# Layer-norm statistics scheduled earlier, with the rsqrt factor work batched over several tile groups

A Trainium2 kernel in raw Bass, reviewed for correctness before it was run.

## The reference

~~~python
import numpy as np
import jax
import jax.numpy as jnp
def _softmax(x, axis=-1):
    return jax.nn.softmax(x, axis=axis)
def _gelu(x):
    return jax.nn.gelu(x, approximate=True)
def _silu(x):
    return jax.nn.silu(x)
def _sigmoid(x):
    return jax.nn.sigmoid(x)
def _layernorm(x, axis=-1, eps=1e-05):
    m = jnp.mean(x, axis=axis, keepdims=True)
    v = jnp.var(x, axis=axis, keepdims=True)
    return (x - m) / jnp.sqrt(v + eps)
def _scatter_add(tgt, idx, src, axis=0):
    return tgt.at[idx].add(src)
def _segment_sum(src, seg, n):
    return jax.ops.segment_sum(src, seg, n)
kernel_name = 'mk_prb_d1_jaxref_r8_fd708a'
def setup_inputs(seed: int=0):
    np.random.seed(seed)
    _w = jnp.asarray
    def _L0_attn_setup():
        import jax, jax.numpy as jnp
        import numpy as np
        N_HEADS = 16
        LOCAL_WINDOW = 64
        ROPE_BASE = 10000.0
        def _rotate_half(x):
            x1 = x[..., 0::2]
            x2 = x[..., 1::2]
            return jnp.stack((-x2, x1), axis=-1).reshape(x.shape)
        def _rope_cache(T, hd, dtype):
            half = hd // 2
            inv_freq = 1.0 / ROPE_BASE ** (jnp.arange(half, dtype=dtype) / half)
            t = jnp.arange(T, dtype=dtype)
            freqs = t[:, None] * inv_freq[None, :]
            cos = jnp.repeat(jnp.cos(freqs), 2, axis=-1)
            sin = jnp.repeat(jnp.sin(freqs), 2, axis=-1)
            return (cos, sin)
        key = jax.random.key(seed)
        k1, k2, k3, k4 = jax.random.split(key, 4)
        B, T, C = (2, 256, 128)
        x = jax.random.normal(k1, (B, T, C), dtype=jnp.float32)
        Wqkv = jax.random.normal(k2, (3 * C, C), dtype=jnp.float32) * 0.02
        Wproj = jax.random.normal(k3, (C, C), dtype=jnp.float32) * 0.02
        bproj = jax.random.normal(k4, (C,), dtype=jnp.float32) * 0.02
        return {'x': x, 'Wqkv': Wqkv, 'Wproj': Wproj, 'bproj': bproj}
    _L0_attn_in = _L0_attn_setup()
    def _L0_ffn_setup():
        import jax, jax.numpy as jnp
        import numpy as np
        NUM_EXPERTS = 8
        TOP_K = 2
        D = 128
        H = 4 * D
        B, S = (4, 256)
        key = jax.random.key(seed)
        ks = jax.random.split(key, 8)
        s = 0.02
        return {'x': jax.random.normal(ks[0], (B, S, D), dtype=jnp.float32), 'gate_w': jax.random.normal(ks[1], (NUM_EXPERTS, D), dtype=jnp.float32) * s, 'gate_b': jnp.zeros((NUM_EXPERTS,), dtype=jnp.float32), 'w1': jax.random.normal(ks[2], (NUM_EXPERTS, D, H), dtype=jnp.float32) * s, 'b1': jnp.zeros((NUM_EXPERTS, H), dtype=jnp.float32), 'w2': jax.random.normal(ks[3], (NUM_EXPERTS, H, D), dtype=jnp.float32) * s, 'b2': jnp.zeros((NUM_EXPERTS, D), dtype=jnp.float32)}
    _L0_ffn_in = _L0_ffn_setup()
    _d = {'L0_attn_x': _L0_attn_in['x'], 'L0_attn_Wqkv': _L0_attn_in['Wqkv'], 'L0_attn_Wproj': _L0_attn_in['Wproj'], 'L0_attn_bproj': _L0_attn_in['bproj'], 'L0_ffn_gate_w': _L0_ffn_in['gate_w'], 'L0_ffn_gate_b': _L0_ffn_in['gate_b'], 'L0_ffn_w1': _L0_ffn_in['w1'], 'L0_ffn_b1': _L0_ffn_in['b1'], 'L0_ffn_w2': _L0_ffn_in['w2'], 'L0_ffn_b2': _L0_ffn_in['b2']}
    _x0 = _d['L0_attn_x']
    _d['L0_attn_x'] = jax.random.normal(jax.random.fold_in(jax.random.key(seed), 1), (32, 256, 128), dtype=_x0.dtype)
    del _x0
    return _d
def reference(L0_attn_x, L0_attn_Wqkv, L0_attn_Wproj, L0_attn_bproj, L0_ffn_gate_w, L0_ffn_gate_b, L0_ffn_w1, L0_ffn_b1, L0_ffn_w2, L0_ffn_b2):
    def _L0_attn_ref(x, Wqkv, Wproj, bproj):
        import jax, jax.numpy as jnp
        import numpy as np
        N_HEADS = 16
        LOCAL_WINDOW = 64
        ROPE_BASE = 10000.0
        def _rotate_half(x):
            x1 = x[..., 0::2]
            x2 = x[..., 1::2]
            return jnp.stack((-x2, x1), axis=-1).reshape(x.shape)
        def _rope_cache(T, hd, dtype):
            half = hd // 2
            inv_freq = 1.0 / ROPE_BASE ** (jnp.arange(half, dtype=dtype) / half)
            t = jnp.arange(T, dtype=dtype)
            freqs = t[:, None] * inv_freq[None, :]
            cos = jnp.repeat(jnp.cos(freqs), 2, axis=-1)
            sin = jnp.repeat(jnp.sin(freqs), 2, axis=-1)
            return (cos, sin)
        B, T, C = x.shape
        H = N_HEADS
        hd = C // H
        qkv = (x @ Wqkv.T).reshape(B, T, 3, H, hd).transpose(2, 0, 3, 1, 4)
        q, k, v = (qkv[0], qkv[1], qkv[2])
        cos, sin = _rope_cache(T, hd, x.dtype)
        cos = cos[None, None]
        sin = sin[None, None]
        q = q * cos + _rotate_half(q) * sin
        k = k * cos + _rotate_half(k) * sin
        scale = 1.0 / jnp.sqrt(jnp.asarray(hd, dtype=x.dtype))
        scores = jnp.einsum('bhqd,bhkd->bhqk', q, k) * scale
        i = jnp.arange(T)[:, None]
        j = jnp.arange(T)[None, :]
        allow = (j <= i) & (jnp.abs(i - j) <= LOCAL_WINDOW)
        scores = jnp.where(allow[None, None], scores, jnp.asarray(-jnp.inf, dtype=x.dtype))
        attn = jax.nn.softmax(scores, axis=-1)
        y = jnp.einsum('bhqk,bhkd->bhqd', attn, v)
        y = y.transpose(0, 2, 1, 3).reshape(B, T, C)
        return y @ Wproj.T + bproj
    def _L0_ffn_ref(x, gate_w, gate_b, w1, b1, w2, b2):
        import jax, jax.numpy as jnp
        import numpy as np
        NUM_EXPERTS = 8
        TOP_K = 2
        D = 128
        H = 4 * D
        B, S = (4, 256)
        orig_shape = x.shape
        xf = x.reshape(-1, orig_shape[-1])
        gates = xf @ gate_w.T + gate_b
        weights, indices = jax.lax.top_k(gates, TOP_K)
        weights = jax.nn.softmax(weights, axis=-1)
        out = jnp.zeros_like(xf)
        for e in range(NUM_EXPERTS):
            w_e = jnp.sum(weights * (indices == e), axis=-1, keepdims=True)
            h = jax.nn.gelu(xf @ w1[e] + b1[e], approximate=False)
            out = out + w_e * (h @ w2[e] + b2[e])
        return out.reshape(orig_shape)
    x = L0_attn_x
    xn = _layernorm(x, axis=-1)
    x = x + _L0_attn_ref(xn, L0_attn_Wqkv, L0_attn_Wproj, L0_attn_bproj) + _L0_ffn_ref(xn, L0_ffn_gate_w, L0_ffn_gate_b, L0_ffn_w1, L0_ffn_b1, L0_ffn_w2, L0_ffn_b2)
    return x
_drawn_inputs = setup_inputs
def setup_inputs(seed=0):
    import zlib
    import numpy as np
    out = dict(_drawn_inputs(seed))
    spreads = {'L0_ffn_gate_b': (0.0, 0.1), 'L0_ffn_b1': (0.0, 0.48), 'L0_ffn_b2': (0.0, 0.1)}
    factors = {'L0_attn_Wqkv': 6.39, 'L0_attn_Wproj': 6.27, 'L0_attn_bproj': 2.773}
    for name, (base, spread) in spreads.items():
        noise = np.random.default_rng([zlib.crc32(name.encode()), seed]).standard_normal(out[name].shape)
        drawn = base * np.exp(spread * noise) if base else spread * noise
        out[name] = jnp.asarray(drawn.astype(out[name].dtype))
    for name, factor in factors.items():
        out[name] = (out[name] * factor).astype(out[name].dtype)
    return out
~~~

## The kernel before

This version passed the check below.

Parts that the change does not touch are left out, as marked.

~~~python
import concourse.bass as bass
from concourse import mybir
from contextlib import ExitStack
NT = 64
NP = 32
NU = 4 * NP
NE = 8
SL = 256
NS = 64 + 7
CUT = 26
NW = 4
NV = 2
NQ = 4
GR = (0,) + tuple(range(4, NT + 1, 6))
BT = (0, 2) + tuple(range(4, NT + 1, 3))
NG = len(GR) - 1
NB = len(BT) - 1
W = 132
ROW0 = 2 + NS * SL
NF = 16
AHEAD = 10
FIRST = -22
ROUTE = 18
SPREAD = (1.0, 1.7, 2.6, 2.1)
def schedule():
    order = [("warm", 16), ("clear",)]
    order += [("stats", 0, p) for p in range(2)] + [("norm", 0), ("turn", 0), ("xt", 0), ("turn", 1), ("xt", 1)]
    order += [("stats", 1, p) for p in range(3)] + [("norm", 1), ("vg", 0), ("vput", 0), ("vstore", 0), ("vg", 1),
                                                    ("vput", 1), ("vstore", 1)]
    order += [("stats", 2, p) for p in range(3)] + [("norm", 2)]
    first = ((), (), (), (("yT", -7),))
    middle = ((("add", 20), ("out", -4), ("mput", 4), ("residual", -8)), (("hi", 19), ("mget", 3)),
              (("norm_y", -6), ("rest", 18), ("expand", 2)), (("rope", 21), ("mid", 17)))
    late = ((("turn_qk", 20), ("lo", 16)), (("turn_o", -5), ("msplit", 7), ("write", 15)),
            (("qk", 22), ("turn_y", -6)), (("load", 13), ("vload", 5), ("proj", -7), ("turn_m", 5)))
    def norm_first(q):
        i, k = divmod(q - FIRST, 4)
        for n, what in ((2 * i + 2, ("", "xt", "vput", "")[k]), (2 * i + 3, ("", "", "", "xt")[k]),
                        (2 * i + 1, ("vput", "", "", "")[k])):
            if what and 2 <= n < NB:
                order.append((what, n))
    def norm_middle(q):
        if q == ROUTE + 5 or q == ROUTE + 6:
            order.append(("route", q - ROUTE - 1))
    def norm_late(q):
        i, k = divmod(q - FIRST, 4)
        for n, what in ((2 * i + 2, ("turn", "vg", "vstore", "")[k]), (2 * i + 3, ("", "", "turn", "vg")[k]),
                        (2 * i + 1, ("vstore", "", "", "")[k])):
            if what and 2 <= n < NB:
                order.append((what, n))
        for g in range(3, NG):
            d = FIRST + 4 * (g - 1) - q
            if 6 <= d <= 8:
                order.append(("stats", g, 8 - d))
            if d == 6:
                order.append(("norm", g))
        for g in range(2, NG):
            d = FIRST + 4 * (g - 1) - q
            order.extend(("apply", g, j) for j, at in enumerate((4, 3, 2, 2, 1, 0)) if d == at)
        if q == FIRST + 3:
            order.append(("ones",))
        if q - FIRST in (4, 5, 6):
            order.append(("bias", q - FIRST - 4))
        if q == ROUTE + 4 or q == ROUTE + 5:
            order.append(("count", q - ROUTE - 4))
        if ROUTE <= q < ROUTE + 4 or ROUTE + 7 <= q < ROUTE + 10:
            order.append(("route", q - ROUTE - (q > ROUTE + 3)))
        if q == ROUTE + 9:
            order.append(("clear_ends",))
    def put(stages, q):
        order.extend((what, (q + d) // 4) for what, d in stages[q % 4] if 0 <= (q + d) // 4 < NP)
    def pieces(k):
        return [k] if 0 <= k < 10 else [n for n in (2 * k - 10, 2 * k - 9) if n < NP] if k >= 10 else []
    moved, due = 0, 0.0
    routed = ROUTE + 10
    for q in range(FIRST, NU + 12):
        if q == 4 * CUT + 1:
            order.append(("up", 0))
            for i in range(NS):
                if i + 3 < NS:
                    order.extend([("eload", i + 3), ("wload", i + 3)])
                if i + 2 < NS:
                    order.append(("etr", i + 2))
                if i + 1 < NS:
                    order.append(("up", i + 1))
                order.append(("down", i))
        norm_first(q)
        put(first, q)
        if 0 <= q < NU:
            order.append(("scoresT", q))
        if 0 <= q - 1 < NU:
            order.append(("pv", q - 1))
        norm_middle(q)
        put(middle, q)
        if q < -AHEAD and (q - FIRST) % 2:
            order.append(("warm", 3))
        if 0 <= q + AHEAD < NU:
            order.append(("scores", q + AHEAD))
        put(late, q)
        norm_late(q)
        if q == 4 * CUT - 4:
            for i in range(3):
                order.extend([("eload", i), ("wload", i)])
        if q == 4 * CUT:
            order.extend([("etr", 0), ("etr", 1)])
        due += SPREAD[q % 4] if q >= routed else 0
        while moved < 2 * NT and moved < due:
            order.append(("scatter", moved // 2, moved % 2, q + AHEAD + 1))
            moved += 1
        k = q - (4 * CUT + 2)
        for n in pieces(k):
            order.append(("fetch", n))
        for n in pieces(k - 3):
            order.append(("combine", n))
            if (CUT + n) % NP < CUT:
                order.append(("store", (CUT + n) % NP))
        if (q - 8) % 4 == 0 and CUT <= (q - 8) // 4 < NP:
            order.append(("store", (q - 8) // 4))
    return order
def attention_moe_kernel(nc, x, wqkv, wproj, bproj, gate_w, gate_b, w1, b1, w2, b2, cf, cb, out):
    f32 = mybir.dt.float32
    bf16 = mybir.dt.bfloat16
    i32 = mybir.dt.int32
    ALU = mybir.AluOpType
    ACT = mybir.ActivationFunctionType
    AX = mybir.AxisListType
    P = 128
    F = 512
    NEG = -3.0e38
    EPS = 1e-5
    SCALE = 8.0 ** -0.5
    ORDER = schedule()
    SC0, ST0 = 4 * CUT + 1 + AHEAD, 4 * CUT + 1
    Dst = [nc.dram_tensor(f"stack_{i}", (2, 6, P, 256), bf16).ap() for i in range(3)]
    Vd = nc.dram_tensor("values", (NT * P, P), f32).ap()
    Md = nc.dram_tensor("maxima", (2, 3 * 32, P), bf16).ap()
    Xs = nc.dram_tensor("slots_x", (NS * SL, W), f32).ap()
    b1t = nc.dram_tensor("bias_1", (NE, P, 4), f32).ap()
    Ys = nc.dram_tensor("chosen_y", (ROW0 + 2 * NT * 128, P), f32).ap()
    ctx = ExitStack()
    with ctx:
        def sb(name, shape, dt=f32):
            return ctx.enter_context(nc.sbuf_tensor(name, shape, dt))
# ... lines 144 to 178 left out
        QK = sb("QK", [P, NQ, 2, 8 * 256], bf16)
        V = sb("V", [P, NV, 3, 8, 48])
# ... lines 181 to 186 left out
        PT = sb("PT", [P, 2, 1024])
# ... lines 188 to 202 left out
        G = sb("G", [P, NT * NE])
# ... lines 204 to 229 left out
        ps = ctx.enter_context(nc.psum_tensor("ps", [P, 8, 512], f32))
        def semaphore(name):
            return ctx.enter_context(nc.semaphore(name))
        d_i, d_q, d_c, d_cb, d_k, d_z = (semaphore(n) for n in ("d_i", "d_q", "d_c", "d_cb", "d_k", "d_z"))
        d_vs = [semaphore(f"d_vs{i}") for i in range(2)]
        d_vl = [semaphore(f"d_vl{i}") for i in range(NV)]
        d_b, d_bt, e_bt, a_bt, v_wv = (semaphore(n) for n in ("d_b", "d_bt", "e_bias", "a_bias", "v_wv"))
        d_x = [semaphore(f"d_x{g}") for g in range(NG)]
        d_sc = [semaphore(f"d_sc{i}") for i in range(2)]
        d_w = [semaphore(f"d_w{i}") for i in range(3)]
        d_r = [semaphore(f"d_r{i}") for i in range(NQ)]
        d_m = [semaphore(f"d_m{i}") for i in range(2)]
        d_v = [semaphore(f"d_v{i}") for i in range(2)]
        d_e = [semaphore(f"d_e{i}") for i in range(4)]
        d_ew = [semaphore(f"d_ew{i}") for i in range(NW)]
        d_ey = [semaphore(f"d_ey{i}") for i in range(4)]
        d_g = [semaphore(f"d_g{i}") for i in range(NF)]
        d_o, d_one = semaphore("d_o"), semaphore("d_one")
        e_xt, e_vg, e_rt, e_qk, e_qt, e_sc, e_mt, e_st = (semaphore("e_" + n) for n in (
            "xt", "values", "route", "qk", "qkT", "scores", "maxT", "scoresT"))
        e_pv, e_ot, e_yt, e_pr, e_xs, e_up, e_dn = (semaphore("e_" + n) for n in (
            "pv", "outT", "yT", "proj", "slotT", "up", "down"))
        v_init, v_bst, v_stat, v_nrm, v_xn, v_gate, v_rt, v_rs = (semaphore("v_" + n) for n in (
            "init", "bnstats", "stat", "norm", "xn", "gate", "route", "slots"))
        v_rb, v_rc, v_rr, v_mx, v_ms, v_rd, v_ys, v_att = (semaphore("v_" + n) for n in (
            "rope_b", "rope", "rest", "max", "msplit", "recip", "y", "attention"))
        v_xs, v_to, v_wt, v_y, v_row, v_cmb, v_end = (semaphore("v_" + n) for n in (
            "slotT", "slot_row", "slot_weight", "expert", "row", "combine", "last_slot"))
        a_xn, a_xt, a_px, a_vp, a_ve, a_hi, a_mid, a_mt = (semaphore("a_" + n) for n in (
            "xn", "xnT", "gate_exp", "values", "spread", "hi", "mid", "maxT"))
        a_exp, a_os, a_yt, a_gel = (semaphore("a_" + n) for n in ("exp", "out", "yT", "gelu"))
        p_init, p_cb, p_nrm, p_xn, p_lo, p_b, p_cmb = (semaphore("p_" + n) for n in (
            "init", "const", "norm", "xn", "lo", "bias", "combine"))
        block = ctx.enter_context(nc.Block())
        LOADS_Q = 4 * 16
        LOADS_C = 16
        LOADS_K = 2 * 16
        ROUTED_POS, ROUTED_TE = 26, 34
        PNRM = 14
        ON_POOL, ON_ACT = (0, 3, 4), (1, 2, 5)
        xv = x.rearrange("(t p) c -> p t c", p=P)
        unused = Xs[64 * SL:, :].rearrange("(p j) c -> p (j c)", p=P).rearrange("p (n f) -> p n f", n=NS - 64)
        slots = Xs.rearrange("(n p j) c -> n p (j c)", p=P, j=2)
        yv = Ys[ROW0:, :].rearrange("(t p a) c -> p t a c", p=P, a=2)
        ov_ = out.rearrange("(t p) c -> p t c", p=P)
        def xn_ready(u):
            if u < GR[2]:
                return v_xn, u + 1
            g, j = divmod(u - GR[2], 6)
            return (p_xn, 3 * g + ON_POOL.index(j) + 1) if j in ON_POOL else (a_xn, 3 * g + ON_ACT.index(j) + 1)
        def bank(n):
            return (7, 4)[n] if n < 2 else 6 - n % 2
        def batch(u):
            return u // 2 if u < 4 else (u - 4) // 3 + 2
        def v3(t):
            return t[:].rearrange("p (t e) -> p t e", e=NE)
        def b64(ap):
            return ap.unsqueeze(1).broadcast_to((P, NT, NE))
        def b8(ap):
            return ap.unsqueeze(2).broadcast_to((P, NT, NE))
        def qk_rows(i, g, n, s, hh, c0, w):
            return QK[64 * g:64 * g + n, s, i, hh * 256 + c0:hh * 256 + c0 + w]
        @block.sync
        def _(e):
            for g in range(NG):
                e.dma_start(xr[:, GR[g]:GR[g + 1], :], xv[:, GR[g]:GR[g + 1], :]).then_inc(d_x[g], 16)
            for what, *a in ORDER:
                if what == "ones":
                    e.wait_ge(p_cb, 1)
                    for n in range(NQ):
                        for g in range(2):
                            e.dma_start(QK[64 * g + 48:64 * g + 51, n, 1, :].rearrange("p (r c) -> p r c", c=P),
                                        onesb[0:3, :].unsqueeze(1).broadcast_to((3, 16, P))).then_inc(d_one, 16)
                elif what == "vstore":
                    n = a[0]
                    u0, m = BT[n], BT[n + 1] - BT[n]
                    e.wait_ge(a_vp, n + 1)
                    e.dma_start(Vd.rearrange("(t p) c -> p t c", p=P)[:, u0:u0 + m, :],
                                Vt[:, n % 2, 0:m * P].rearrange("p (t c) -> p t c", c=P)).then_inc(d_vs[n % 2], 16)
                elif what == "vload":
                    b = a[0]
                    for n in range(NB):
# ... lines 312 to 318 left out
                    e.dma_start(Vc[:, b % NV, 1, :], Vd[r0 + 64:r0 + 192, :]).then_inc(d_vl[b % NV], 16)
                elif what == "bias" and a[0] == 2:
                    e.wait_ge(a_bt, 1)
                    e.dma_start(b1t.rearrange("e p c -> p e c"), b1s[:]).then_inc(d_bt, 16)
# ... lines 323 to 402 left out
        def _(e):
            b4, b5, b6, b7 = [], [], [], []
            for what, *a in ORDER:
# ... lines 406 to 409 left out
                elif what == "turn":
                    n = a[0]
                    B = bank(n)
# ... lines 413 to 420 left out
                elif what == "vg":
                    n = a[0]
                    B = bank(n)
# ... lines 424 to 435 left out
                    elif B == 6:
                        b6 = emptied
                    else:
                        b7 = emptied
                elif what == "bias" and a[0] == 0:
                    e.wait_ge(d_i, 16)
                    e.wait_ge(d_b, 16)
# ... lines 443 to 448 left out
                elif what == "count":
                    e.wait_ge(p_cb, 1)
                    e.wait_ge(v_rt, 13)
                    for sem, v in b6:
                        e.wait_ge(sem, v)
                    e.matmul(ps[:, 6, :], onesb if a[0] else upper, Mb[:], start=True, stop=True,
                             skip_group_check=True).then_inc(e_rt, 1)
                    b6 = [(v_rt, 18 if a[0] else 14)]
                elif what == "qk":
                    b = a[0]
# ... lines 459 to 479 left out
                elif what == "scores":
# ... lines 481 to 488 left out
                    for blk in range(2):
                        for g in range(2):
                            r, q0 = 64 * g, 64 * blk
                            e.matmul(ps[q0:q0 + 64, g, :].rearrange("p (h k) -> p h k", h=4), unit[r:r + 64, 0:64],
                                     (win0 if t + blk == 0 else win)[r:r + 64, :].unsqueeze(1).broadcast_to((64, 4, P)),
                                     start=True, stop=False, skip_group_check=True)
                    for h4 in range(4):
                        hh = 2 * h4 + c
                        for q0, w0, m in ((0, 0, 64), (64, 0, 64)) if t == 0 else ((128, 64, 64), (192, 128, 64)):
                            for g in range(2):
                                k = e.matmul(ps[q0 % P:q0 % P + m, g, h4 * P:(h4 + 1) * P],
# ... lines 500 to 509 left out
                elif what == "scoresT":
# ... lines 511 to 513 left out
                    if a[0]:
                        e.wait_ge(a_exp, a[0])
                    else:
                        e.wait_ge(d_one, 32 * NQ)
                    if a[0] == ST0:
                        e.wait_ge(a_gel, 4 * NS)
                    for blk in range(2) if t == 0 else (None,):
                        for g in range(2):
                            r = 64 * g
                            o = ps[:, 2 + g, :].rearrange("p (h a q) -> p h a q", h=4, a=2)
                            if blk is None:
                                e.matmul(o, win[r:r + 64, :],
                                         unit[r:r + 64, 0:64].unsqueeze(1).unsqueeze(1).broadcast_to((64, 4, 2, 64)),
                                         start=True, stop=False, skip_group_check=True)
                            else:
                                e.matmul(o[:, :, blk, :], (win if blk else win0)[r:r + 64, :],
                                         unit[r:r + 64, 0:64].unsqueeze(1).broadcast_to((64, 4, 64)),
                                         start=blk == 0, stop=False, skip_group_check=True)
                    for h4 in range(4):
                        hh = 2 * h4 + c
                        for q0, w0, m in ((0, 0, P),) if t == 0 else ((128, 64, 64), (192, 128, 64)):
                            for g in range(2):
                                k = e.matmul(ps[:, 2 + g, h4 * P + q0 % P:h4 * P + q0 % P + m],
# ... lines 537 to 539 left out
                elif what == "pv":
# ... lines 541 to 546 left out
                    for g in range(2):
                        for q0, w, n in ((0, 0, P),) if t == 0 else ((0, 1, 64), (64, 2, 64)):
                            for j in range(4):
                                o0 = t * 256 + g * P + q0
# ... lines 551 to 592 left out
                elif what == "up":
# ... lines 594 to 597 left out
                    if i < 2:
                        e.wait_ge(*((v_mx, SC0) if s == 0 else (a_exp, ST0)))
                    for c in range(4):
                        if i >= 2 and c % 2 == 0:
                            e.wait_ge(a_gel, 4 * (i - 2) + c + 2)
                        k = e.matmul(ps[:, 2 * s + c // 2, (c % 2) * SL:(c % 2 + 1) * SL], w1b[:, i % NW, c * P:(c + 1) * P],
# ... lines 604 to 606 left out
                elif what == "down":
# ... lines 608 to 610 left out
                    e.wait_ge(a_gel, 4 * i + 4)
                    for sem, v in (b5 if s else b4):
                        e.wait_ge(sem, v)
                    for j in range(2):
                        for c in range(4):
                            k = e.matmul(ps[:, bk, j * P:(j + 1) * P], hb[:, s, c, j * P:(j + 1) * P],
                                         w2b[:, i % NW, c * P:(c + 1) * P], start=c == 0, stop=c == 3,
                                         skip_group_check=True)
                    k.then_inc(e_dn, 1)
                    if s:
                        b5 = [(v_y, 3 * i + 1)]
                    else:
                        b4 = [(v_y, 3 * i + 1)]
        @block.vector
        def _(e):
            nrm = 0
            e.memset(zer[:], 0.0).then_inc(v_init, 1)
            for what, *a in ORDER:
                if what == "stats":
                    g = a[0]
                    e.wait_ge(d_x[g], 16)
                    u0 = GR[g] + 2 * a[1]
                    for u in range(u0, u0 + 2):
                        if u >= 4:
                            e.wait_ge(v_stat, u - 3)
                        e.bn_stats(bst[:, u % 4, :], xr[:, u, :]).then_inc(v_bst, 1)
                    for u in range(u0, u0 + 2):
                        e.wait_ge(v_bst, u + 1)
                        e.bn_aggr(mv[:, u, :], bst[:, u % 4, :]).then_inc(v_stat, 1)
                elif what == "norm":
                    g = a[0]
                    u0, u1 = GR[g], GR[g + 1]
                    y, a_, b_ = nw[:, 0, u0:u1], nw[:, 1, u0:u1], rs[:, u0:u1]
                    e.wait_ge(v_stat, u1)
                    e.tensor_scalar(a_, mv[:, u0:u1, 1], EPS, None, ALU.add).then_inc(v_nrm, 1)
                    nrm += 1
                    e.wait_ge(v_nrm, nrm)
                    e.tensor_scalar(y.bitcast(i32), a_.bitcast(i32), 1, None, ALU.logical_shift_right).then_inc(v_nrm, 1)
                    nrm += 1
                    e.wait_ge(v_nrm, nrm)
                    e.tensor_scalar(b_.bitcast(i32), y.bitcast(i32), -1.0, float(0x5f3759df), ALU.mult,
                                    ALU.add).then_inc(v_nrm, 1)
                    nrm += 1
                    if g >= 2:
                        continue
                    for _ in range(3):
                        e.wait_ge(v_nrm, nrm)
                        e.scalar_tensor_tensor(out=y, in0=b_, scalar=-0.5, in1=b_, op0=ALU.mult,
                                               op1=ALU.mult).then_inc(v_nrm, 1)
                        e.wait_ge(v_nrm, nrm + 1)
                        e.tensor_tensor(y, y, a_, ALU.mult).then_inc(v_nrm, 1)
                        e.wait_ge(v_nrm, nrm + 2)
                        e.scalar_tensor_tensor(out=b_, in0=y, scalar=1.5, in1=b_, op0=ALU.add,
                                               op1=ALU.mult).then_inc(v_nrm, 1)
                        nrm += 3
                    e.wait_ge(v_nrm, nrm)
                    for u in range(u0, u1):
                        e.tensor_scalar(xn[:, u, 0:P], xr[:, u, :], mv[:, u, 0:1], rs[:, u:u + 1], ALU.subtract,
                                        ALU.mult).then_inc(v_xn, 1)
                    if g:
                        continue
                    e.wait_ge(d_q, LOADS_Q)
                    e.tensor_copy(wv_s[:, :, 0:16], wv_f.rearrange("p (n c) -> p n c", c=16)).then_inc(v_wv, 1)
                    e.tensor_copy(wv_s[:, :, 16], gw_s[:]).then_inc(v_wv, 1)
                elif what == "vput":
                    n = a[0]
                    u0, u1 = BT[n], BT[n + 1]
                    e.wait_ge(e_vg, n + 1)
                    e.tensor_tensor(G[:, u0 * NE:u1 * NE].rearrange("p (t e) -> p t e", e=NE),
                                    ps[:, bank(n), 0:(u1 - u0) * 136].rearrange("p (t e c) -> p t e c", c=17, e=NE)[
                                        :, :, :, 16], gb_s[:].unsqueeze(1).broadcast_to((P, u1 - u0, NE)),
                                    ALU.add).then_inc(v_gate, 1)
                elif what == "route":
# ... lines 684 to 743 left out
                    elif part == 6:
# ... lines 745 to 758 left out
                        e.wait_ge(v_end, 1)
                        e.tensor_scalar(c8[:, 1, :], c8[:, 1, :], 0.0, None, ALU.max).then_inc(v_end, 1)
                        e.wait_ge(v_end, 2)
                        e.tensor_copy(ends[:], c8[:, 1, :]).then_inc(v_end, 1)
                    elif part == 7:
# ... lines 764 to 770 left out
                        e.tensor_tensor(v3(t1), v3(t1), b64(c8[:, 0, :]), ALU.add).then_inc(v_rs, 1)
                        for n, oh in enumerate((oh1, oh2)):
                            e.wait_ge(v_rs, 2 + 2 * n)
                            e.tensor_tensor(t2[:], t1[:], oh[:], ALU.mult).then_inc(v_rs, 1)
# ... lines 775 to 777 left out
                        e.tensor_copy(pos[:], pof[:]).then_inc(v_rt, 1)
                    else:
                        e.tensor_scalar(te[:, 0, :], starts, c8[:, 4, 0:1], None, ALU.is_ge).then_inc(v_rt, 1)
                        for ex in range(1, NE - 1):
# ... lines 782 to 814 left out
                elif what == "scores":
                    b, t, c = a[0] // 4, a[0] // 2 % 2, a[0] % 2
                    e.wait_ge(e_sc, a[0] + 1)
                    if a[0] % 4 == 0 and b >= 2:
                        e.wait_ge(v_ms, 4 * (b - 2) + 2)
                    mo = mx[:, b % 2, :].rearrange("p (g h c t) -> p g h c t", g=2, h=4, c=2)
                    e.tensor_reduce(mo[:, :, :, c, t], ps[:, 0:2, :].rearrange("p g (h k) -> p g h k", k=P), AX.X,
                                    ALU.max, negate=True).then_inc(v_mx, 1)
                elif what == "msplit":
                    b = a[0]
# ... lines 825 to 854 left out
                elif what == "etr":
# ... lines 856 to 869 left out
                    if i >= 4:
                        e.wait_ge(d_ey[i % 4], 32 * (i // 4))
                    e.tensor_tensor(to[:, i % 4, :], eq[:, i % 2, 0, :], spare[:, i, :], ALU.max).then_inc(v_to, 1)
                    e.tensor_tensor(wt[:, i % 4, :], eq[:, i % 2, 1, :], r[:, :, P + 3], ALU.add).then_inc(v_wt, 1)
                elif what == "down":
# ... lines 875 to 881 left out
                                    b2b[:, i % NW, :].unsqueeze(1).broadcast_to((P, 2, P)), ALU.add).then_inc(v_y, 1)
                    e.wait_ge(v_y, 3 * i + 1)
                    e.wait_ge(v_wt, i + 1)
                    e.wait_ge(v_to, 3 * i + 3)
                    for j in range(2):
                        e.tensor_scalar(yb[:, i % 4, j, :], yb[:, i % 4, j, :], wt[:, i % 4, j:j + 1], None,
                                        ALU.mult).then_inc(v_y, 1)
                elif what == "combine":
                    b = (CUT + a[0]) % NP
                    e.wait_ge(p_cmb, a[0] + 1)
                    if b < CUT:
                        e.wait_ge(v_att, b + 1)
                    e.tensor_tensor(xr[:, 2 * b:2 * b + 2, :], xr[:, 2 * b:2 * b + 2, :], gy[:, a[0] % NF, :, 0, :],
                                    ALU.add).then_inc(v_cmb, 1)
        @block.scalar
        def _(e):
            e.dma_start(cf_s[:, 0:128], cf[:, 0:128]).then_inc(d_i, 16)
            e.dma_start(wq_s[:], wqkv[:, 0:256]).then_inc(d_q, 16)
            e.dma_start(wv_f, wqkv[:, 256:384]).then_inc(d_q, 16)
            e.dma_start(gw_s[:], gate_w).then_inc(d_q, 16)
            e.dma_start(gb_s[:], gate_b.partition_broadcast(P)).then_inc(d_q, 16)
            e.dma_start(cb_f, cb).then_inc(d_cb, 16)
            e.dma_start(cf_s[:, 128:], cf[:, 128:]).then_inc(d_c, 16)
            for o, i in ((wp_s[:], wproj), (bp_s[:], bproj.partition_broadcast(P))):
                e.dma_start(o, i).then_inc(d_k, 16)
            e.dma_start(b1r, b1).then_inc(d_b, 16)
            e.wait_ge(v_init, 1)
            e.activation(PT[:, 0, 0:8], zer[:, 0:8], ACT.Exp)
            for what, *a in ORDER:
                if what == "apply" and a[1] in ON_ACT:
                    g, u = a[0], GR[a[0]] + a[1]
                    e.wait_ge(p_nrm, PNRM * (g - 1))
                    e.activation(xn[:, u, 0:P], xr[:, u, :], ACT.Identity, bias=nb[:, u:u + 1],
                                 scale=rs[:, u:u + 1]).then_inc(a_xn, 1)
                elif what == "xt":
                    n = a[0]
                    e.wait_ge(e_xt, n + 1)
                    e.activation(xnT[:, BT[n] * P:BT[n + 1] * P], ps[:, bank(n), 0:(BT[n + 1] - BT[n]) * P],
                                 ACT.Copy).then_inc(a_xt, 1)
                elif what == "vput":
                    n = a[0]
                    m = BT[n + 1] - BT[n]
                    e.wait_ge(v_gate, n + 1)
                    if n >= 2:
                        e.wait_ge(d_vs[n % 2], 16 * (n // 2))
                    e.activation(Vt[:, n % 2, 0:m * P].rearrange("p (n c) -> p n c", c=16),
                                 ps[:, bank(n), 0:m * 136].rearrange("p (n c) -> p n c", c=17)[:, :, 0:16],
                                 ACT.Copy).then_inc(a_vp, 1)
                elif what == "expand":
                    b = a[0]
                    e.wait_ge(d_vl[b % NV], 32 * (b // NV + 1))
                    if b >= NV:
                        e.wait_ge(e_pv, 4 * (b - NV) + 4)
                    else:
                        e.wait_ge(p_init, 2)
                    e.activation(V[:, b % NV, :, :, :].rearrange("p w n (a s) -> p (w n) a s", s=16)[:, :, 0:3:2, 0:8],
                                 Vc[:, b % NV, :, :].rearrange("p w (n a s) -> p (w n) a s", a=2, s=8),
                                 ACT.Copy).then_inc(a_ve, 1)
                elif what == "bias" and a[0] == 1:
                    e.wait_ge(e_bt, 1)
                    e.activation(b1s[:].rearrange("p e c -> p c e"), ps[:, 4, 0:32].rearrange("p (c e) -> p c e", e=NE),
                                 ACT.Copy).then_inc(a_bt, 1)
                elif what == "route" and a[0] == 3:
                    e.wait_ge(v_rt, 12)
                    e.activation(pe_[:], pe_[:], ACT.Exp).then_inc(a_px, 1)
# ... lines 947 to 988 left out
                    e.wait_ge(e_pv, 4 * b + 4)
                    if b:
                        e.wait_ge(e_ot, b)
                    e.activation(Os[:], ps[:, 4, :], ACT.Copy).then_inc(a_os, 1)
                elif what == "yT":
                    b = a[0]
                    e.wait_ge(e_yt, b + 1)
                    if b:
                        e.wait_ge(e_pr, b)
                    e.activation(yT[:], ps[:, 7, 0:256], ACT.Copy).then_inc(a_yt, 1)
                elif what == "up":
                    i = a[0]
                    s = i % 2
                    if i >= 2:
                        e.wait_ge(e_dn, i - 1)
                    for c in range(4):
                        e.wait_ge(e_up, 2 * i + c // 2 + 1)
                        e.activation(hb[:, s, c, :], ps[:, 2 * s + c // 2, (c % 2) * SL:(c % 2 + 1) * SL], ACT.Gelu,
                                     bias=b1b[:, i % NW, c:c + 1]).then_inc(a_gel, 1)
        @block.gpsimd
        def _(e):
            e.memset(V[:].rearrange("p a w n s -> p (a w n s)"), 0.0).then_inc(p_init, 1)
            e.wait_ge(p_init, 1)
            e.memset(V[:].rearrange("p a w n (c s) -> p (a w n) c s", s=16)[:, :, 0:3:2, 8:9], 1.0).then_inc(p_init, 1)
            e.wait_ge(p_init, 2)
            e.memset(ones8[:], 1.0).then_inc(p_init, 1)
            e.wait_ge(d_cb, 16)
            e.tensor_copy(cb_s[:], cb_f).then_inc(p_cb, 1)
            for what, *a in ORDER:
                if what == "norm" and a[0] >= 2:
                    g = a[0]
                    u0, u1 = GR[g], GR[g + 1]
                    y, a_, b_ = nw[:, 0, u0:u1], nw[:, 1, u0:u1], rs[:, u0:u1]
                    n1, n2 = nb[:, u0:u1], mv[:, u0:u1, 0]
                    k = PNRM * (g - 2)
                    e.wait_ge(v_nrm, 24 + 3 * (g - 1))
                    for _ in range(3):
                        e.tensor_tensor(y, b_, b_, ALU.mult).then_inc(p_nrm, 1)
                        e.wait_ge(p_nrm, k + 1)
                        e.tensor_tensor(y, y, a_, ALU.mult).then_inc(p_nrm, 1)
                        e.wait_ge(p_nrm, k + 2)
                        e.tensor_scalar(y, y, -0.5, 1.5, ALU.mult, ALU.add).then_inc(p_nrm, 1)
                        e.wait_ge(p_nrm, k + 3)
                        e.tensor_tensor(b_, b_, y, ALU.mult).then_inc(p_nrm, 1)
                        k += 4
                        e.wait_ge(p_nrm, k)
                    e.tensor_tensor(n1, n2, b_, ALU.mult).then_inc(p_nrm, 1)
                    e.wait_ge(p_nrm, k + 1)
                    e.tensor_scalar(n1, n1, -1.0, 0.0, ALU.mult, ALU.add).then_inc(p_nrm, 1)
                elif what == "apply" and a[1] in ON_POOL:
                    g, u = a[0], GR[a[0]] + a[1]
                    e.wait_ge(p_nrm, PNRM * (g - 1))
                    e.tensor_scalar(xn[:, u, 0:P], xr[:, u, :], mv[:, u, 0:1], rs[:, u:u + 1], ALU.subtract,
                                    ALU.mult).then_inc(p_xn, 1)
                elif what == "lo":
                    b = a[0]
                    e.wait_ge(v_rr, b + 1)
                    e.wait_ge(a_mid, b + 1)
                    e.tensor_tensor(sp[:, b % 2, :, 2, :], rr[:, b % 2, :].rearrange("p (a t) -> p a t", a=2),
                                    sp[:, b % 2, :, 1, :], ALU.subtract).then_inc(p_lo, 1)
                elif what == "scatter":
                    u, n, unit_ = a
                    if u == 0:
                        e.wait_ge(v_rt, ROUTED_POS)
                        e.wait_ge(v_row, 4)
                        e.wait_ge(d_z, 16 * (1 + NE))
                        e.wait_ge(v_xn, GR[2])
                        e.wait_ge(a_xn, (NT - GR[2]) // 2)
                        e.wait_ge(p_xn, (NT - GR[2]) // 2)
                    e.wait_ge(e_sc, min(unit_, NU))
                    e.indirect_dma_start(out=Xs, out_offset=bass.IndirectOffsetOnAxis(ap=pos[:, n, u:u + 1], axis=0),
                                         in_=xn[:, u, :], in_offset=None).then_inc(d_sc[n], 16)
                elif what == "down":
                    i = a[0]
                    e.wait_ge(v_y, 3 * i + 3)
                    for j in range(2):
                        e.indirect_dma_start(out=Ys, out_offset=bass.IndirectOffsetOnAxis(ap=to[:, i % 4, j:j + 1], axis=0),
                                             in_=yb[:, i % 4, j, :], in_offset=None).then_inc(d_ey[i % 4], 16)
                elif what == "combine":
                    n = a[0] % NF
                    e.wait_ge(d_g[n], 16 * (a[0] // NF + 1))
                    e.tensor_tensor(gy[:, n, :, 0, :], gy[:, n, :, 0, :], gy[:, n, :, 1, :], ALU.add).then_inc(p_cmb, 1)
                elif what == "wload":
# ... lines 1072 to 1076 left out
def _constants():
# ... lines 1078 to 1084 left out
    C = np.repeat(cos[:, d // 2], 16, axis=1)
    S = np.repeat(sin[:, d // 2] * sign, 16, axis=1)
    C = np.concatenate([C, C], 1).reshape(2, 128, 256).transpose(1, 0, 2).reshape(128, 512)
    S = np.concatenate([S, S], 1).reshape(2, 128, 256).transpose(1, 0, 2).reshape(128, 512)
# ... lines 1089 to 1102 left out
    cb = np.concatenate([np.eye(128), row == col, win, win0, up, np.ones((128, 128))], 1).astype(np.float32)
    return np.ascontiguousarray(cf.astype(np.float32)), np.ascontiguousarray(cb)
def kernel(**inputs):
    import numpy as _np
# ... lines 1107 to 1120 left out
    args = [nc.dram_tensor(k, a.shape, _mybir.dt.from_np(a.dtype), kind="ExternalInput").ap()
            for k, a in arrays.items()]
    o = nc.dram_tensor("out_0", (8192, 128), _mybir.dt.float32, kind="ExternalOutput").ap()
    attention_moe_kernel(nc, *args, o)
    r = _run(nc, [arrays], core_ids=[0])
    return r.results[0]["out_0"].reshape(32, 256, 128)
~~~

## The change

The bn_stats pieces of the middle tile groups move forward into the lead-in steps, two pieces per step. The inverse-square-root work is done per batch of groups listed in `NR` rather than per group, so VectorE and GpSimd issue fewer small instructions. `factors(g)` maps a group to the batch whose `p_nrm` count its apply step must wait for. Two applies of group 2 also move a little later.

~~~diff
--- before.py
+++ after.py
@@ -13,8 +13,9 @@
 NQ = 4
 GR = (0,) + tuple(range(4, NT + 1, 6))
 BT = (0, 2) + tuple(range(4, NT + 1, 3))
 NG = len(GR) - 1
+NR = (0, 1, 2, 3, 4, 6, 9, 10, 11)
 NB = len(BT) - 1
 W = 132
 ROW0 = 2 + NS * SL
 NF = 16
@@ -47,17 +48,18 @@
         for n, what in ((2 * i + 2, ("turn", "vg", "vstore", "")[k]), (2 * i + 3, ("", "", "turn", "vg")[k]),
                         (2 * i + 1, ("vstore", "", "", "")[k])):
             if what and 2 <= n < NB:
                 order.append((what, n))
-        for g in range(3, NG):
-            d = FIRST + 4 * (g - 1) - q
-            if 6 <= d <= 8:
-                order.append(("stats", g, 8 - d))
-            if d == 6:
-                order.append(("norm", g))
+        d = q - FIRST
+        some = [(3, d)] if d < 3 else [divmod(2 * d + 6 + n, 3) for n in range(2)] if d < 12 else []
+        some += [(g, 8 - FIRST - 4 * (g - 1) + q) for g in (9, 10) if 6 <= FIRST + 4 * (g - 1) - q <= 8]
+        for g, p in some:
+            order.append(("stats", g, p))
+            if p == 2 and g + 1 in NR:
+                order.append(("norm", NR.index(g + 1) - 1))
         for g in range(2, NG):
             d = FIRST + 4 * (g - 1) - q
-            order.extend(("apply", g, j) for j, at in enumerate((4, 3, 2, 2, 1, 0)) if d == at)
+            order.extend(("apply", g, j) for j, at in enumerate((4, 3, 2, 2, 1, 0) if g > 2 else (4, 1, 1, 2, 1, 0)) if d == at)
         if q == FIRST + 3:
             order.append(("ones",))
         if q - FIRST in (4, 5, 6):
             order.append(("bias", q - FIRST - 4))
@@ -276,8 +278,10 @@
             if u < GR[2]:
                 return v_xn, u + 1
             g, j = divmod(u - GR[2], 6)
             return (p_xn, 3 * g + ON_POOL.index(j) + 1) if j in ON_POOL else (a_xn, 3 * g + ON_ACT.index(j) + 1)
+        def factors(g):
+            return max(i for i in range(len(NR)) if NR[i] <= g) - 1
         def bank(n):
             return (7, 4)[n] if n < 2 else 6 - n % 2
         def batch(u):
             return u // 2 if u < 4 else (u - 4) // 3 + 2
@@ -638,9 +642,9 @@
                         e.wait_ge(v_bst, u + 1)
                         e.bn_aggr(mv[:, u, :], bst[:, u % 4, :]).then_inc(v_stat, 1)
                 elif what == "norm":
                     g = a[0]
-                    u0, u1 = GR[g], GR[g + 1]
+                    u0, u1 = GR[NR[g]], GR[NR[g + 1]]
                     y, a_, b_ = nw[:, 0, u0:u1], nw[:, 1, u0:u1], rs[:, u0:u1]
                     e.wait_ge(v_stat, u1)
                     e.tensor_scalar(a_, mv[:, u0:u1, 1], EPS, None, ALU.add).then_inc(v_nrm, 1)
                     nrm += 1
@@ -909,9 +913,9 @@
             e.activation(PT[:, 0, 0:8], zer[:, 0:8], ACT.Exp)
             for what, *a in ORDER:
                 if what == "apply" and a[1] in ON_ACT:
                     g, u = a[0], GR[a[0]] + a[1]
-                    e.wait_ge(p_nrm, PNRM * (g - 1))
+                    e.wait_ge(p_nrm, PNRM * factors(g))
                     e.activation(xn[:, u, 0:P], xr[:, u, :], ACT.Identity, bias=nb[:, u:u + 1],
                                  scale=rs[:, u:u + 1]).then_inc(a_xn, 1)
                 elif what == "xt":
                     n = a[0]
@@ -1016,9 +1020,9 @@
             e.tensor_copy(cb_s[:], cb_f).then_inc(p_cb, 1)
             for what, *a in ORDER:
                 if what == "norm" and a[0] >= 2:
                     g = a[0]
-                    u0, u1 = GR[g], GR[g + 1]
+                    u0, u1 = GR[NR[g]], GR[NR[g + 1]]
                     y, a_, b_ = nw[:, 0, u0:u1], nw[:, 1, u0:u1], rs[:, u0:u1]
                     n1, n2 = nb[:, u0:u1], mv[:, u0:u1, 0]
                     k = PNRM * (g - 2)
                     e.wait_ge(v_nrm, 24 + 3 * (g - 1))
@@ -1036,9 +1040,9 @@
                     e.wait_ge(p_nrm, k + 1)
                     e.tensor_scalar(n1, n1, -1.0, 0.0, ALU.mult, ALU.add).then_inc(p_nrm, 1)
                 elif what == "apply" and a[1] in ON_POOL:
                     g, u = a[0], GR[a[0]] + a[1]
-                    e.wait_ge(p_nrm, PNRM * (g - 1))
+                    e.wait_ge(p_nrm, PNRM * factors(g))
                     e.tensor_scalar(xn[:, u, 0:P], xr[:, u, :], mv[:, u, 0:1], rs[:, u:u + 1], ALU.subtract,
                                     ALU.mult).then_inc(p_xn, 1)
                 elif what == "lo":
                     b = a[0]
~~~

## The check

The check is the build for the chip, then a run in the instruction-level simulator with its race detector on. The run must end, and the outputs must be finite and agree with the reference within bounds. The ways it can end:

A. it passes
B. a data race: two accesses to the same memory (SBUF, PSUM or DRAM) that nothing orders, a PSUM bank conflict among them
C. a semaphore race: a wait that different increments can meet, or an increment or clear that is not ordered with a wait and can change what the wait sees
D. deadlock or hang: instructions wait on each other for ever, whether the build finds the cycle, the simulator stops, or the run times out
E. NaN or inf turns up in an output or on the way
F. wrong values: finite, but they differ from the reference by more than the check allows
G. a read of memory that was never written or still holds another tile's data, or an access out of bounds
H. the build refuses the kernel: no space, an operand or instruction that the hardware rules do not allow, or a check of the builder such as low-precision accumulation
I. the chip stops the program with an error

## The review, before the run

**Batches and waits, if each batch runs once.** `GR` is 0, 4, 10, …, 58, 64, which gives 11 groups. `NR` gives batches {0}, {1}, {2}, {3}, {4,5}, {6,7,8}, {9}, {10}. `factors` returns 1, 2, 3, 3, 4, 4, 4, 5, 6 for groups 2 to 10. Batch r ends on GpSimd at `p_nrm` = 14(r-1), so these waits are right. VectorE's `v_nrm` is 24 after batches 0 and 1 and grows by 3 per batch, so GpSimd's `24 + 3 * (g - 1)` is right too. All of this needs each batch to appear exactly once and in order.

**Stats order, traced with d = q - FIRST.**
- d = 0..2 emit (3,0), (3,1), (3,2), then norm 3.
- d = 3..5 emit groups 4 and 5, then norm 4.
- d = 6..9 emit (6,0) through (8,1).
- d = 10 gives `divmod(26,3)` and `divmod(27,3)`: (8,2) with norm 5, then (9,0).
- d = 11 gives 28 and 29: (9,1) and (9,2), then norm 6.

The next line adds `for g in (9, 10) if 6 <= FIRST + 4 * (g - 1) - q <= 8`. For g = 9 that is 32 - d in 6..8, so d = 24, 25, 26 emit (9,0), (9,1), (9,2) again, with norm 6 again. Group 10 follows at d = 28..30 with norm 7. Nothing shown removes the duplicates. This is the place that deserves the least trust.

**Second norm 6.** VectorE raises `v_nrm` from 39 to 42 while rewriting `nw` and `rs[:, 52:58]`. GpSimd's second norm 6 waits for 24 + 15 = 39, which the first pass already met. It then reads `rs` and `nw` and writes `y` and `b_`, with nothing ordering it after VectorE's second writes. GpSimd's other waits (`v_rr`, `a_mid` in "lo") name earlier VectorE work.

Its internal waits start at k = 56, but `p_nrm` already stands at 70. The Newton chain therefore loses its own read-after-write waits as well.

**Norm 7.** GpSimd waits for `v_nrm` >= 42, which the second norm 6 satisfies. VectorE's seed for group 10 lands at 45. GpSimd can square `rs[:, 58:64]` before or during VectorE's write.

**Applies of group 9.** These wait for `p_nrm` >= 70, already met by the first pass. The ScalarE apply reads `rs` and `nb` while GpSimd may still be rewriting them. Group 10 waits for 84, which the second norm 6 reaches, so it does not wait for norm 7 either.

**`bst` on VectorE.** After the first pass `v_bst` is 58. In the second pass `e.wait_ge(v_bst, u + 1)` asks for 53..58, so `bn_aggr` reads `bst` with no effective wait on the `bn_stats` just before it. Group 10 inherits the same slack of six. The Trainium skill's VectorE page ("DVE Perf Modes") says the drain does not make a same-engine read-after-write safe.

**Values, if no detector looked.** VectorE could overwrite a refined `rs` with the raw bit-trick seed after GpSimd's refinement. Group 9 rows would then be off by percents. The detector should report the unordered accesses first.

**Checked and safe.**
- Hang: the duplicates only raise the counts, so every wait is still reached.
- Group 2 applies: (4,1,1,2,1,0) keeps ScalarE order 1, 2, 5 and GpSimd order 0, 3, 4, so `xn_ready` holds. Tiles 10 to 12 are applied by FIRST+3, ahead of turn 4 at FIRST+4.
- Early stats: each waits for `d_x[g]`, and all the loads are issued at the start.
- Batches 4 and 5: `nw`, `rs`, `nb` and `mv` are indexed by tile, so wider slices do not overlap other batches.
- Batch norms precede their applies: norm 4 at d = 5 against apply at d = 8, and norm 5 at d = 10 against d = 16.
- PSUM banks, shapes and dtypes are untouched. The slices stay within 64 columns.
- Semaphores: `v_nrm`, `v_bst` and `p_nrm` each have one incrementing engine, so a data race is the likelier report than a semaphore race.

Chances: A 3%, B 87%, C 4%, D 1%, E 1%, F 3%, G 0.5%, H 0.3%, I 0.2%.

Forecast: B

## The result

The version failed with a data race.

~~~text
RaceCondition: Single-core race (core 0)
READ(bst) without proper synchronization with prior op WRITE(bst) which is DVE instruction #238, but this READ is only synchronized with DVE instructions through #233.
Prior Instruction I-13329 : DVE BNStats wait:S[v_stat]>=49 out=[dt.float32@bst_set:[[24, 128], [1, 6]]] in=[dt.float32@xr_set+6656:[[8192, 128], [1, 128]]]  update:S[v_bnstats]++1
Current Instruction I-13333 : DVE BNStatsAggregate wait:S[v_bnstats]>=53 out=[dt.float32@mv_set+104:[[128, 128], [1, 2]]] in=[dt.float32@bst_set:[[24, 128], [1, 6]]]  update:S[v_stat]++1
~~~

## The repair

A later version passed the same check. Against the failing version:

~~~diff
--- before.py
+++ after.py
@@ -44,19 +44,19 @@
         if q == ROUTE + 5 or q == ROUTE + 6:
             order.append(("route", q - ROUTE - 1))
     def norm_late(q):
         i, k = divmod(q - FIRST, 4)
         for n, what in ((2 * i + 2, ("turn", "vg", "vstore", "")[k]), (2 * i + 3, ("", "", "turn", "vg")[k]),
                         (2 * i + 1, ("vstore", "", "", "")[k])):
             if what and 2 <= n < NB:
                 order.append((what, n))
         d = q - FIRST
-        some = [(3, d)] if d < 3 else [divmod(2 * d + 6 + n, 3) for n in range(2)] if d < 12 else []
+        some = [(3, d)] if d < 3 else [divmod(n, 3) for n in (2 * d + 6, 2 * d + 7) if n < 27]
         some += [(g, 8 - FIRST - 4 * (g - 1) + q) for g in (9, 10) if 6 <= FIRST + 4 * (g - 1) - q <= 8]
         for g, p in some:
             order.append(("stats", g, p))
             if p == 2 and g + 1 in NR:
                 order.append(("norm", NR.index(g + 1) - 1))
         for g in range(2, NG):
             d = FIRST + 4 * (g - 1) - q
             order.extend(("apply", g, j) for j, at in enumerate((4, 3, 2, 2, 1, 0) if g > 2 else (4, 1, 1, 2, 1, 0)) if d == at)
         if q == FIRST + 3:
~~~

## Why

**The cause.** Two lines of `norm_late` both emit the stats pieces of group 9. The first is `[divmod(2 * d + 6 + n, 3) for n in range(2)] if d < 12 else []`. At d = 10 it gives `divmod(26, 3)` and `divmod(27, 3)`, which are (8, 2) and (9, 0). At d = 11 it gives `divmod(28, 3)` and `divmod(29, 3)`, which are (9, 1) and (9, 2). The bound `d < 12` therefore runs three pieces too far.

The second is `for g in (9, 10) if 6 <= FIRST + 4 * (g - 1) - q <= 8`. For group 9 the condition is 6 <= 32 - d <= 8, so it emits (9, 0), (9, 1) and (9, 2) again at d = 24, 25 and 26. Because (9, 2) appears twice, `("norm", 6)` appears twice as well.

**From there to the message.** VectorE's stats code names its semaphore values by tile: `e.wait_ge(v_stat, u - 3)` before `bn_stats` and `e.wait_ge(v_bst, u + 1)` before `bn_aggr`. These hold only if each tile is processed once, in tile order.

`GR[9]` is 4 + 6 × 8 = 52, so the piece (9, 0) covers tiles 52 and 53. The tool's operands agree: `xr_set+6656` is 52 × 128, `mv_set+104` is 52 × 2, and the slot is 52 % 4 = 0, the start of `bst`. The waits agree too, with 49 = 52 - 3 and 53 = 52 + 1.

On the first pass `v_bst` stands at 52 before tile 52. Waiting for 53 then really means waiting for that tile's `bn_stats`, and there is no race. After the first pass `v_bst` and `v_stat` both stand at 58.

On the second pass the wait for 53 is already met by tile 52's earlier `bn_stats`, so it does not cover the new write. The checker finds `bn_aggr` reading `bst` after DVE instruction #238 while ordered only through #233. The reported pair is therefore the second emission of (9, 0), at d = 24.

**Further damage not reached by this run.** The second `norm 6` at d = 26 would leave GpSimd's wait `24 + 3 * (g - 1)` = 39 already met. It would also shift the `p_nrm` and `v_nrm` counts for group 10. The message stops before that, so these races are read from the code, not shown by the run.

**The repair.** The one changed line becomes `[divmod(n, 3) for n in (2 * d + 6, 2 * d + 7) if n < 27]`. The bound now falls on the piece number. Since 27 is piece (9, 0), the early list ends with (8, 2) at d = 10. At d = 10 the value 27 is dropped, at d = 11 both values are dropped, and later steps give nothing. The removed `if d < 12` is no longer needed.

Group 9 then comes only from the second line, at d = 24 to 26, and `norm 6` comes once, at d = 26. That is ahead of group 9's applies, which start at d = 28.

This is a cure. The tile-named waits become exact again, and no wait or count was loosened to quiet the checker. `NR`, `factors`, the `GR[NR[g]]` slices and the changed offsets of group 2's applies stand in the passing version just as in the failing one, so they were not the fault.

**Not settled.** Which wait ordered VectorE through #233 is not determined, since parts of the vector stream are left out. Whether the output would have been wrong was not run.

## On a chip

The reported pair might do no harm: the Trainium skill's VectorE page ("DVE Perf Modes") measured stale same-engine reads with no semaphore but found one intervening DVE op removes them, and the second `bn_stats` of the piece stands between here, though that measurement did not use these instructions. The duplicated `norm 6` is the greater danger by the code, since VectorE's rewrite of `rs[:, 52:58]` is unordered with GpSimd's refinement and could leave raw seeds in use. Neither was run on a chip.

## The review in hindsight

The forecast of B was right, and so was the cause. The deciding step was listing the emitted pieces for each d and seeing that "d = 24, 25, 26 emit (9,0), (9,1), (9,2) again". The paragraph on `bst` then named the very access the tool reported, with the waits 53..58 against a count of 58.

One flaw is the order. The review put the `rs` and `nw` races of the second `norm 6` first and `bst` fourth, without saying which would be met earliest. VectorE's program order settles that for its own accesses: its second (9, 0) comes at d = 24, and its second `norm 6` only at d = 26.

The other is the phrase "the `bn_stats` just before it". The code runs both `bn_stats` of a piece before the first `bn_aggr`, so one instruction lies between. That matters for harm on a chip, by the page the review cited, though not for the checker.

## What to carry to other kernels

When a schedule is built from several list expressions, write out every item each one emits at its boundary steps and check that each item appears exactly once. A bound on the step is not a bound on the item when one step emits several items. Waits whose values are computed from a tile or batch index hold only while each index is processed once and in order. A duplicate that adds increments need not hang such a wait; it can make it, and the later waits on that semaphore, true too early.
